# A change to a kernel

A Trainium2 kernel in raw Bass. Each change is traced through the code before it is run; then its result is given, and at the end why.

## The inputs

From the reference program:

~~~python
kernel_name = 'mk_flamingo_gated_d2_seqx_r2_a54e1a'
~~~

The reference program's inputs, by name, type and shape:

~~~text
x: float32 [8, 224, 512]
ctx_1024: float32 [8, 750, 512]
mask_BxSxS2_bf1: bool [8, 224, 750]
g_xattn: float32 [2]
g_ffn: float32 [2]
L0_xattn_Wq: float32 [512, 512]
L0_xattn_Wk: float32 [512, 512]
L0_xattn_Wv: float32 [512, 512]
L0_xattn_Wo: float32 [512, 512]
L0_ffn_w1: float32 [2048, 512]
L0_ffn_conv_w: float32 [2048, 1, 3]
L0_ffn_conv_b: float32 [2048]
L0_ffn_w2: float32 [512, 2048]
L1_xattn_Wq: float32 [512, 512]
L1_xattn_Wkv: float32 [512, 1024]
L1_xattn_Wo: float32 [512, 512]
L1_ffn_w_gate: float32 [1408, 512]
L1_ffn_w_up: float32 [1408, 512]
L1_ffn_w_down: float32 [512, 1408]
~~~

## The kernel

This version passes the check below. Parts that the changes do not touch are left out, as marked.

~~~python
from contextlib import ExitStack
import concourse.bass as bass
from concourse import mybir
F32 = mybir.dt.float32
BF16 = mybir.dt.bfloat16
I32 = mybir.dt.int32
U8 = mybir.dt.uint8
ALU = mybir.AluOpType
ACT = mybir.ActivationFunctionType
AX = mybir.AxisListType
P = 128
B, S, D, M = 8, 224, 512, 750
HALF = S // 2
KC = D // P
# ... lines 15 to 17 left out
EPS = 1e-5
MASKED = 2.0 ** 100
SPLIT_TERMS = ((0, 0), (0, 1), (1, 0))
class Chain:
    def __init__(self, eng, sem):
        self.eng, self.sem, self.base, self.k = eng, sem, 0, 0
    def link(self, ins):
        ins.then_inc(self.sem, 1)
        self.k += 1
        self.eng.wait_ge(self.sem, self.base + self.k)
    def enter_loop(self, i, per_turn):
        self.before = self.base + self.k
        self.per_turn = per_turn
        self.base, self.k = i * per_turn + self.before, 0
    def leave_loop(self, turns):
        assert self.k == self.per_turn, ("links in a turn", self.k)
        self.base, self.k = self.before + turns * self.per_turn, 0
def inverse_root(link, v, y, t):
    nc_v = link.nc.vector
    link(nc_v.tensor_scalar(v, v, EPS, None, ALU.add))
    link(nc_v.tensor_scalar(t.bitcast(I32), v.bitcast(I32), 1, None, ALU.logical_shift_right))
    link(nc_v.tensor_scalar(y.bitcast(I32), t.bitcast(I32), -1.0, float(0x5F3759DF), ALU.mult, ALU.add))
    for _ in range(3):
        link(nc_v.scalar_tensor_tensor(t, y, -0.5, y, ALU.mult, ALU.mult))
        link(nc_v.tensor_tensor(t, t, v, ALU.mult))
        link(nc_v.scalar_tensor_tensor(y, t, 1.5, y, ALU.add, ALU.mult))
# ... lines 44 to 59 left out
def cross_attention(nc, tag, x_in, x_out, ctx_t, weights, gate, masks, H):
# ... lines 61 to 68 left out
    def quarter_units(q, b):
# ... lines 70 to 84 left out
        if (b + 1).exists():
            turn = ((0, 1, 2), (3,), (4, 5), ()) if stacked else ((0, 1), (2,), (3, 4, 5), ())
# ... lines 87 to 115 left out
    with ExitStack() as ctx:
        def sb(name, shape, dt):
            return ctx.enter_context(nc.sbuf_tensor(f"{tag}_{name}", shape, dt))
# ... lines 119 to 121 left out
        def sem(name):
            sems.append(nc.alloc_semaphore(f"{tag}_{name}"))
            return sems[-1]
# ... lines 125 to 136 left out
        xin = sb("xin", [HALF, 2, D], F32)
        xn = sb("xn", [HALF, 2, D], F32)
        xnT = sb("xnT", [P, 2, KC, S], BF16)
        stats = sb("stats", [HALF, 2, 6], F32)
        mv = sb("mv", [HALF, 2, 2], F32)
        root = sb("root", [HALF, 7, 2], F32)
        bearer = sb("bearer", [HALF, 2], F32)
# ... lines 144 to 172 left out
        g_in, ctx_in, x_in_s, xres_in = sem("g_in"), sem("ctx_in"), sem("x_in"), sem("xres_in")
# ... lines 174 to 177 left out
        sp_steps = sem("sp_steps")
# ... lines 179 to 181 left out
        xn_ready = sem("xn_ready")
# ... lines 183 to 185 left out
        moments, roots = sem("moments"), sem("roots")
        sm_ready, sm_done, o_done = sem("sm_ready"), sem("sm_done"), sem("o_done")
        dve_own, pool_own = sem("dve_own"), sem("pool_own")
# ... lines 189 to 194 left out
        class Units:
# ... lines 196 to 202 left out
            def enter_loop(self, i):
                self.before = self.base + self.k
                self.base, self.k, self.start = self.before + i * (2 * self.per_row), 0, self.before
            def leave_loop(self):
                assert self.k == 2 * self.per_row, (self.k, self.per_row)
                self.base, self.k = self.before + PAIRS * 2 * self.per_row, 0
# ... lines 209 to 240 left out
        def _(sp):
# ... lines 242 to 251 left out
            def settle():
                sp.sem_inc(sp_steps, 1)
# ... lines 254 to 260 left out
            def load_x(b):
                if b.number == 0:
                    at = 0
                else:
                    at = value(b.index)
                    sp.wait_ge(xn_ready, at)
                    settle()
                sp.dma_start(xin[:, :, :], x_in[bass.ds(at, 1), :, :, :].rearrange(
                    "o s p d -> p (o s) d")).then_inc(x_in_s, 16)
# ... lines 270 to 282 left out
            def load_residual(b):
# ... lines 284 to 286 left out
                sp.dma_start(xo[:, :, :], x_in[bass.ds(at, 1), :, :, :].rearrange(
                    "o s p d -> p (o s) d")).then_inc(xres_in, 16)
# ... lines 289 to 313 left out
            def move_maxima(b, g, n_done):
                sp.wait_ge(unit_done, n_done)
                for part in range(3):
                    c0 = (0 if stacked else 8) + g * H2
                    dst = q_st[m_row + part:m_row + part + 1, b.parity, c0 * S:(c0 + H2) * S]
                    sp.dma_start(dst.rearrange("o (h s) -> o h s", h=H2),
                                 m_parts[:, g, part, :]).then_inc(m_in[g], 16)
# ... lines 321 to 354 left out
            sp.sem_inc(out_sent, 1)
# ... lines 356 to 369 left out
            walk(sp.Fori, quarter, prologue, enter, leave)
            sp.wait_ge(out_sent, B * 2 * 16 + 1)
        @block.gpsimd
        def _(pool):
            chain = Chain(pool, pool_own)
# ... lines 375 to 377 left out
            nc.gpsimd.memset(root[:, 4, :], EPS)
            nc.gpsimd.memset(root[:, 5, :], -0.5)
            chain.link(nc.gpsimd.memset(root[:, 6, :], 1.5))
            nc.gpsimd.memset(v_st[:, :, :, :, DK:DK + 1], 1.0).then_inc(preset, 1)
            def row_roots(b):
                v, y, t, half_v, eps, minus_half, three_halves = (root[:, k, :] for k in range(7))
                pool.wait_ge(moments, b.index + 1)
                if b.number != 0:
                    pool.wait_ge(xn_ready, b.index)
                chain.link(nc.gpsimd.tensor_tensor(v, mv[:, :, 1], eps, ALU.add))
                nc.gpsimd.tensor_tensor(y, v, minus_half, ALU.pow)
                chain.link(nc.gpsimd.tensor_tensor(half_v, v, minus_half, ALU.mult))
                for n in range(2):
                    chain.link(nc.gpsimd.tensor_tensor(t, y, y, ALU.mult))
                    chain.link(nc.gpsimd.tensor_tensor(t, t, half_v, ALU.mult))
                    chain.link(nc.gpsimd.tensor_tensor(t, t, three_halves, ALU.add))
                    ins = nc.gpsimd.tensor_tensor(y, y, t, ALU.mult)
                    if n == 0:
                        chain.link(ins)
                ins.then_inc(roots, 1)
            row_roots(Item(0, 0, 0))
# ... lines 399 to 406 left out
            def prologue(b):
                pool.wait_ge(preset, 4 if masks else 3)
                row_roots(b + 1)
            def quarter(q, b):
                if b.exists():
                    for h in range(q * HC, (q + 1) * HC):
                        if h == 2 * HC + HC // 2 and (b + 2).exists():
                            row_roots(b + 2)
# ... lines 415 to 420 left out
            walk(pool.Fori, quarter, prologue, lambda i: chain.enter_loop(i, 2 * 9), lambda: chain.leave_loop(PAIRS))
        @block.scalar
        def _(act):
# ... lines 424 to 499 left out
            def prologue(b):
# ... lines 501 to 503 left out
                for step in prologue_steps(b):
                    if step[0] == "heads":
                        if step[1] == 0:
# ... lines 507 to 509 left out
                    if step == ("M", 1, b):
                        split_ctx(b + 1, 0, units.k)
                    unit_hi_part(step)
# ... lines 513 to 535 left out
            walk(act.Fori, quarter, prologue, units.enter_loop, units.leave_loop)
        @block.vector
        def _(dve):
            own = Chain(dve, dve_own)
            link = Linker(nc, own)
# ... lines 541 to 548 left out
            def row_moments(b):
                dve.wait_ge(x_in_s, (b.index + 1) * 16)
                for s in range(2):
                    link(nc.vector.bn_stats(stats[:, s, :], xin[:, s, :]))
                nc.vector.memset(bearer[:, :], 0.0)
                nc.vector.bn_aggr(mv[:, 0, :], stats[:, 0, :])
                nc.vector.bn_aggr(mv[:, 1, :], stats[:, 1, :]).then_inc(moments, 1)
            def normalise(b):
                dve.wait_ge(roots, b.index + 1)
                for s in range(2):
                    ins = nc.vector.tensor_scalar(xn[:, s, :], xin[:, s, :], mv[:, s, 0:1], root[:, 1, s:s + 1],
                                                  ALU.subtract, ALU.mult)
                ins.then_inc(xn_ready, 1)
# ... lines 562 to 566 left out
            def unit_lo_part(unit):
# ... lines 568 to 572 left out
                if kind == "OP":
                    dve.wait_ge(unit_mm, n)
                    dve.wait_ge(xres_in, (b.index + 1) * 16)
                    nc.vector.scalar_tensor_tensor(xo[:, k, :], bank[0:HALF, :], tg[0:HALF, 0:1], xo[:, k, :],
                                                   ALU.mult, ALU.add).then_inc(unit_done, 1)
# ... lines 578 to 606 left out
            def maximum(b, h, s):
# ... lines 608 to 610 left out
                if masks:
# ... lines 612 to 615 left out
                    ins = nc.vector.tensor_tensor_reduce(
                        out=sm_[0:HALF, 0:2, 0:MK], in0=sm_[0:HALF, 0:2, 0:MK],
                        in1=mask_b[:, b.parity, s, :].rearrange("p (k m) -> p k m", k=2), scale=-1.0,
                        scalar=3.0e38, op0=ALU.add, op1=ALU.min, accum_out=out)
# ... lines 620 to 622 left out
            def outputs(b, g):
# ... lines 624 to 627 left out
                link(nc.vector.tensor_tensor(acc[:, :, :, 0:DK], acc[:, :, :, 0:DK], o_lo[:, :, :, :], ALU.add))
                dst = o32[:, b.parity if stacked else 0, :, g * G * DK:(g + 1) * G * DK].rearrange("p s (g d) -> p s g d", g=G)
                nc.vector.tensor_tensor(dst, acc[:, :, :, 0:DK], o_rec[:, :, :].unsqueeze(3).broadcast_to(
                    [P, 2, G, DK]), ALU.mult).then_inc(o_done, 1)
            def prologue(b):
                row_moments(b)
                normalise(b)
# ... lines 635 to 638 left out
                for step in prologue_steps(b):
                    if step == ("K", (0, 0), b):
                        row_moments(b + 1)
                        normalise(b + 1)
                    if step[0] == "heads":
                        for s in range(2):
                            maximum(b, step[1], s)
                        continue
                    if step == ("M", 1, b):
                        split_ctx(b + 1, 0)
                    unit_lo_part(step)
            def quarter(q, b):
# ... lines 651 to 653 left out
                for j in range(HC):
# ... lines 655 to 659 left out
                    if preparing and j == HC - 1:
                        normalise(b + 2)
# ... lines 662 to 667 left out
                    if preparing and j == (HC - 2) // 2:
                        row_moments(b + 2)
# ... lines 670 to 677 left out
            def enter(i):
                own.enter_loop(i, 2 * LINKS)
                units.enter_loop(i)
                his.enter_loop(i)
            def leave():
                own.leave_loop(PAIRS)
                units.leave_loop()
                his.leave_loop()
            LINKS = LINKS_PER_ROW
            walk(dve.Fori, quarter, prologue, enter, leave)
        @block.tensor
        def _(pe):
            units = Units()
            pe.sem_inc(st_ready, H)
# ... lines 692 to 703 left out
            def unit_products(unit):
# ... lines 705 to 710 left out
                if kind == "X" and k == 0:
                    pe.wait_ge(xn_ready, b.index + 1)
# ... lines 713 to 718 left out
                elif not (isinstance(n, int) and n <= 2):
# ... lines 720 to 780 left out
            def values(b, h):
                hd = b.index * H + h
                pe.wait_ge(phi_done, hd + 1)
                pe.wait_ge(plo_done, hd + 1)
                if h % G == 0 and not (b.number == 0 and h == 0):
                    pe.wait_ge(o_done, b.index * GROUPS + h // G)
                for s in range(2):
                    c0 = (s * G + h % G) * VW
                    for j in range(NJ):
                        for part, width in ((0, VW), (1, DK + 1)):
                            ins = nc.tensor.matmul(
                                ob[:, c0:c0 + width],
                                p_hl[0:MC, h % 2, part, j * S + Q0[s]:j * S + Q0[s] + P],
                                v_st[0:MC, b.parity, j, h, 0:width], start=(j == 0 and part == 0),
                                stop=(j == NJ - 1 and part == 1))
                ins.then_inc(pv_done, 1)
            def prologue(b):
                for step in prologue_steps(b):
                    if step[0] == "heads":
                        for s in range(2):
                            scores(b, step[1], s)
                    else:
                        unit_products(step)
                pe.wait_ge(preset, 4 if masks else 3)
            def quarter(q, b):
                slots = slots_of(q, b)
                for j in range(HC):
# ... lines 808 to 816 left out
                    if h < 2 and (b + -1).exists():
                        values(b + -1, H - 2 + h)
                    elif h >= 2 and b.exists():
                        values(b, h - 2)
# ... lines 821 to 828 left out
            walk(pe.Fori, quarter, prologue, units.enter_loop, units.leave_loop)
# ... lines 830 to 832 left out
def bit_ffn(nc, tag, x_in, x_out, w1T, conv_w, conv_b, w2T, gate, old_sems):
# ... lines 834 to 836 left out
    NG = FC // GC
    RING = 4
    W = F * D // P
    with ExitStack() as ctx:
        def sb(name, shape, dt):
            return ctx.enter_context(nc.sbuf_tensor(f"{tag}_{name}", shape, dt))
        def pb(name, shape, dt=F32):
            return ctx.enter_context(nc.psum_tensor(f"{tag}_{name}", shape, dt))
        def sem(name):
            return ctx.enter_context(nc.semaphore(f"{tag}_{name}"))
# ... lines 847 to 858 left out
        ident = sb("ident", [P, P], F32)
        ident_b = sb("ident_b", [P, P], BF16)
        xin = sb("xin", [HALF, 2, D], F32)
        xn = sb("xn", [HALF, 2, D], F32)
# ... lines 863 to 869 stand in the diff
        hmax = sb("hmax", [HALF, 2], F32)
        hinv = sb("hinv", [HALF, 2], F32)
        dq2 = sb("dq2", [HALF, 2], F32)
        diag = sb("diag", [HALF, 2, HALF], F32)
# ... lines 874 to 876 left out
        sB = sb("sB", [P, S], F32)
# ... lines 878 to 886 left out
        xres = sb("xres", [HALF, 2, D], F32)
# ... lines 888 to 895 left out
        small_in, x_in_s, xres_in, out_sent = sem("small_in"), sem("x_in"), sem("xres_in"), sem("out_sent")
        sp_steps, preset, gate_ready = sem("sp_steps"), sem("preset"), sem("gate_ready")
# ... lines 898 to 901 left out
        xn_ready, xq_ready, xT_ready, xqT_ready, dB_mm, dB_ready = (
            sem("xn_ready"), sem("xq_ready"), sem("xT_ready"), sem("xqT_ready"), sem("dB_mm"), sem("dB_ready"))
        up_ready, u_ready, conv_ready, th_ready, h_ready = (
            sem("up_ready"), sem("u_ready"), sem("conv_ready"), sem("th_ready"), sem("h_ready"))
        taps_ready, dq_ready = sem("taps_ready"), sem("dq_ready")
        hm_ready, hmT_ready, hinv_ready, sB_mm, sB_ready = (
# ... lines 908 to 913 stand in the diff
            with engine_loop(0, (B - 2) // 2) as i:
                if enter:
                    enter(i)
                for n in range(2):
                    turn(i * 2 + (1 + n), 1 - n)
            if leave:
                leave()
            turn(B - 1, 1)
            turn(B, 0)
        def in_range(b):
            return not isinstance(b, int) or 0 <= b < B
# ... lines 925 to 935 left out
        def _(sp):
            sp.dma_start(xin[:, :, :], x_in[0:1, :, :, :].rearrange("o s p d -> p (o s) d")).then_inc(x_in_s, 16)
            sp.dma_start(cw[:, :, :], conv_w).then_inc(cw_in, 16)
            for n, w, c in ((0, w1T, KC), (1, w2T, FC)):
                for q in range(4):
                    rows = slice(q * (w.shape[0] // 4), (q + 1) * (w.shape[0] // 4))
                    sp.dma_start(w32[:, n, q * (W // 4):(q + 1) * (W // 4)].rearrange("p (c n) -> p c n", c=c // 4),
                                 w[rows, :].rearrange("(c p) n -> p c n", p=P)).then_inc(w_in[n][q], 16)
# ... lines 944 to 969 stand in the diff
            nc.clear_and_free_semaphores(old_sems)
            nc.gpsimd.memset(ones[:, :], 1.0).then_inc(preset, 1)
            pool.wait_ge(preset, 1)
            nc.gpsimd.memset(ident[:, :], 0.0).then_inc(preset, 1)
            pool.wait_ge(preset, 2)
            nc.gpsimd.affine_select(out=ident[:, :], in_=ident[:, :], compare_op=ALU.not_equal, fill=1.0, base=0,
                                    pattern=[[-1, P]], channel_multiplier=1).then_inc(preset, 1)
# ... lines 977 to 1002 stand in the diff
            def absolute_sum(n, q, wq):
                act.wait_ge(w_in[n][q], 16)
                cols = slice(q * (W // 4), (q + 1) * (W // 4))
                nc.scalar.activation(wq[:, :, :].rearrange("p c n -> p (c n)")[:, cols], w32[:, n, cols], ACT.Abs,
                                     accum_out=part_sums[:, n, 16 + q:17 + q]).then_inc(abs_ready, 1)
            def quantise_w1(g):
                w, q = w1_piece(g)
                own.link(nc.scalar.activation(w, w, ACT.Identity, bias=round_sb[:, 0:1], scale=w_scale[:, 0:1]))
# ... lines 1011 to 1030 left out
            def turn(b, par):
                first = isinstance(b, int) and b == 0
                for g in range(NG if in_range(b) else 0):
                    n = b * NG + g
                    if first and g in (1, 2):
                        quantise_w1(ACT_W1[g + 1])
                    if first and 2 <= g < 6:
                        absolute_sum(1, g - 2, w2q)
                    if not (isinstance(b, int) and n < RING):
                        act.wait_ge(h_ready, n - RING + 1)
                    act.wait_ge(conv_ready, n + 1)
                    for c in range(GC):
                        ch = g * GC + c
                        src = conv[:, g % 2, c * S:(c + 1) * S]
                        nc.scalar.activation(t[:, g % RING, c, :], src, ACT.Identity, bias=cb[:, ch:ch + 1])
                        ins = nc.scalar.activation(th[:, g % RING, c, :], src, ACT.Tanh, scale=0.5,
                                                   bias=cb_half[:, ch:ch + 1])
                    ins.then_inc(th_ready, 1)
                    if g == 0 and in_range(b - 1):
                        row_scales(b - 1)
                if not in_range(b):
                    row_scales(b - 1)
                if in_range(b + 1):
                    prepare(b + 1)
                if first:
                    for g in range(NG):
                        act.wait_ge(w2_rounded, g + 1)
                        w, q = w2_piece(g)
                        nc.scalar.activation(q, w, ACT.Sign, bias=round_sb[:, 1:2]).then_inc(w2_ready, 1)
            def row_scales(b):
                act.wait_ge(sB_mm, b + 1)
                nc.scalar.activation(sB[:, :], sB_ps[:, 0:S], ACT.Copy).then_inc(sB_ready, 1)
# ... lines 1063 to 1074 left out
            turns(act.Fori, turn)
        @block.vector
        def _(dve):
            own = Chain(dve, dve_own)
            link = Linker(nc, own)
            def row_moments(b):
# ... lines 1081 to 1093 stand in the diff
                ins.then_inc(xn_ready, 1)
                dve.wait_ge(xn_ready, b + 1)
                link(nc.vector.tensor_reduce(amax[:, :], xn[:, :, :], AX.X, ALU.max, apply_absolute_value=True))
                link(nc.vector.tensor_scalar(amax[:, :], amax[:, :], 1e-5, None, ALU.max))
            def quantise(b):
                link(nc.vector.reciprocal(inv[:, :], amax[:, :]))
                link(nc.vector.tensor_scalar(inv[:, :], inv[:, :], 127.0, None, ALU.mult))
                for s in range(2):
                    ins = nc.vector.tensor_scalar(xn[:, s, :], xn[:, s, :], inv[:, s:s + 1], ROUND,
# ... lines 1103 to 1116 stand in the diff
                link(nc.vector.tensor_scalar(w_mean[:, n:n + 1], dB_ps[:, n:n + 1], 1.0 / (F * D), 1e-5,
                                             ALU.mult, ALU.max))
                nc.vector.reciprocal(w_scale[:, n:n + 1], w_mean[:, n:n + 1]).then_inc(scale_ready, 1)
            def quantise_w1(g):
                w, q = w1_piece(g)
                link(nc.vector.tensor_scalar(w, w, w_scale[:, 0:1], ROUND, ALU.mult, ALU.add))
                link(nc.vector.tensor_scalar(w, w, -ROUND, -1.0, ALU.add, ALU.max))
                nc.vector.tensor_scalar(q, w, 1.0, None, ALU.min).then_inc(w1_ready[0], 1)
            dve.wait_ge(w_in[0][0], 16)
            link(nc.vector.tensor_reduce(part_sums[:, 0, 0:16], w32[:, 0, 0:W // 4].rearrange(
                "p (a b) -> p a b", a=16), AX.X, ALU.add, apply_absolute_value=True))
            dve.wait_ge(abs_ready, 3)
            link(nc.vector.tensor_copy(part_sums[:, 0, 16:17], part_sums[:, 0, 0:1]))
            nc.vector.tensor_reduce(w_sum[:, 0:1], part_sums[:, 0, 1:20], AX.X, ALU.add).then_inc(sums_ready, 1)
# ... lines 1131 to 1133 left out
            def finish_group(b, par, g):
                dve.wait_ge(th_ready, b * NG + g + 1)
                nc.vector.scalar_tensor_tensor(h[:, par, g * GC:(g + 1) * GC, :], th[:, g % RING, :, :], 1.0,
                                               t[:, g % RING, :, :], ALU.add, ALU.mult).then_inc(h_ready, 1)
            def group(b, g):
                n = b * NG + g
                if not (isinstance(b, int) and n < 2):
# ... lines 1141 to 1158 left out
            def row_maxima(b, par, q):
                if q == 0:
                    dve.wait_ge(h_ready, b * NG + QH // GC)
                return nc.vector.tensor_reduce(hm[:, q, :], h[:, par, q * QH:(q + 1) * QH, :].rearrange(
                    "p c s -> p s c"), AX.X, ALU.max, apply_absolute_value=True)
            def round_hidden(b, par, q):
                dve.wait_ge(h_scaled, b * 2 + q + 1)
                part = slice(q * QH, (q + 1) * QH)
                nc.vector.tensor_scalar(hqT[:, part, :], h[:, par, part, :], ROUND, -ROUND, ALU.add,
                                        ALU.add).then_inc(hq_ready, 1)
            def add_residual(b):
                dve.wait_ge(xres_in, (b + 1) * 16)
                dve.wait_ge(out_sent, b * 32 + 1)
                for s in range(2):
                    dve.wait_ge(down_ready, b * 2 + s + 1)
                    nc.vector.scalar_tensor_tensor(xo[:, s, :], down[0:HALF, s, :], dq2[:, s:s + 1], xres[:, s, :],
                                                   ALU.mult, ALU.add).then_inc(y_ready, 1)
            def turn(b, par):
                if in_range(b):
                    dve.wait_ge(dB_ready, b + 1)
                for g in range(NG):
                    if in_range(b):
                        group(b, g)
                        if g >= 2:
                            finish_group(b, par, g - 2)
                    if in_range(b - 1):
                        if g == 0:
# ... lines 1186 to 1193 stand in the diff
                        if g == 6:
                            dve.wait_ge(abs_ready, 7)
                            nc.vector.tensor_reduce(w_sum[:, 1:2], part_sums[:, 1, 16:20], AX.X,
                                                    ALU.add).then_inc(sums_ready, 1)
# ... lines 1198 to 1218 left out
            turns(dve.Fori, turn, lambda i: own.enter_loop(i, 2 * FFN0_LINKS),
                  lambda: own.leave_loop((B - 2) // 2))
        @block.tensor
        def _(pe):
# ... lines 1223 to 1227 left out
            def prepare(b):
# ... lines 1229 to 1234 left out
                if isinstance(b, int) and b < 2:
# ... lines 1236 to 1249 left out
            def up_group(b, g):
                n = b * NG + g
                if not (isinstance(b, int) and n < 2):
                    pe.wait_ge(u_ready, n - 1)
                if isinstance(b, int) and b == 0:
# ... lines 1255 to 1261 left out
            def conv_group(b, g):
                n = b * NG + g
                if not (isinstance(b, int) and n < 2):
                    pe.wait_ge(th_ready, n - 1)
                if isinstance(b, int) and b == 0:
# ... lines 1267 to 1276 left out
            def turn(b, par):
                if in_range(b):
                    pe.wait_ge(xqT_ready, (b + 1) * 2)
                    up_group(b, 0)
                    for g in range(NG):
                        if g < NG - 1:
                            up_group(b, g + 1)
                        if g == 1 and in_range(b - 1):
                            row_scales(b - 1)
                        conv_group(b, g)
                        if g == 6 and isinstance(b, int) and b == 0:
                            pe.wait_ge(dB_ready, 1)
                            total(1)
                else:
                    row_scales(b - 1)
                if in_range(b + 1):
                    prepare(b + 1)
                if in_range(b - 1):
                    pe.wait_ge(w2_ready, NG)
                    for s in range(2):
                        for c in range(FC):
                            if s == 0 and c % QH == 0:
                                pe.wait_ge(hq_ready, (b - 1) * 2 + c // QH + 1)
                            ins = nc.tensor.matmul(down[0:HALF, s, :], hqT[:, c, s * HALF:(s + 1) * HALF],
                                                   w2q[:, c, :], start=(c == 0), stop=(c == FC - 1))
                        ins.then_inc(down_ready, 1)
                if in_range(b):
                    if in_range(b + 1):
                        pe.wait_ge(dB_ready, b + 2)
                    pe.wait_ge(hm_ready, b + 1)
                    for s in range(2):
                        ins = nc.tensor.transpose(hmT_ps[0:HALF, s * P:(s + 1) * P], hm[:, 0, s * HALF:(s + 1) * HALF],
                                                  ident[:, :])
# ... lines 1310 to 1316 stand in the diff
    return fp4_powers(link, powers, t)
def fp4_divide(link, src, scales, small, t, floor):
    nv = link.nc.vector
    blocks = [src.shape[0], src.shape[1] // 16, 16]
    link(nv.tensor_reduce(small, in_blocks(src), AX.X, ALU.max, apply_absolute_value=True))
# ... lines 1322 to 1324 left out
    link(nv.tensor_tensor(in_blocks(t), in_blocks(src), small.unsqueeze(2).broadcast_to(blocks), ALU.mult))
# ... lines 1326 to 1331 left out
def fp4_rescale(engine, dst, t, scales):
    return engine.tensor_tensor(in_blocks(dst), in_blocks(t), scales.unsqueeze(2).broadcast_to(
        [t.shape[0], t.shape[1] // 16, 16]), ALU.mult)
def fp4_ffn(nc, tag, x_in, x_out, w_gate, w_up, w_down, gate):
    F = w_gate.shape[0]
    FC = F // P
    T = B * S // P
    GROUPS = [(0, 512), (512, 512), (1024, F - 1024)]
    TR = [(0, 4), (4, 4), (8, 3)]
    NG = len(GROUPS)
    x_in = x_in.rearrange("b s p d -> (b s p) d").rearrange("(t p) d -> t p d", p=P)
    x_out = x_out.rearrange("b s p d -> (b s p) d").rearrange("(t p) d -> t p d", p=P)
    with ExitStack() as ctx:
        def sb(name, shape, dt):
            return ctx.enter_context(nc.sbuf_tensor(f"{tag}_{name}", shape, dt))
        def pb(name, shape, dt=F32):
            return ctx.enter_context(nc.psum_tensor(f"{tag}_{name}", shape, dt))
        def sem(name):
            return ctx.enter_context(nc.semaphore(f"{tag}_{name}"))
# ... lines 1351 to 1360 left out
        xin = sb("xin", [P, D], F32)
# ... lines 1362 to 1367 left out
        bearer = sb("bearer", [P, 1], F32)
        stats = sb("stats", [P, 6], F32)
        mv = sb("mv", [P, 2], F32)
        root = sb("root", [P, 7], F32)
# ... lines 1372 to 1389 left out
        g_in, x_in_s, xres_in, out_sent = sem("g_in"), sem("x_in"), sem("xres_in"), sem("out_sent")
        sp_steps, preset, gate_ready = sem("sp_steps"), sem("preset"), sem("gate_ready")
        dve_own, pool_own = sem("dve_own"), sem("pool_own")
        moments, roots = sem("moments"), sem("roots")
        xn_ready, x_scaled, xq_ready = sem("xn_ready"), sem("x_scaled"), sem("xq_ready")
        tb_mm, tb_hi, tb_done = sem("tb_mm"), sem("tb_hi"), sem("tb_done")
        gu_ready, th_ready, gated, h_made = sem("gu_ready"), sem("th_ready"), sem("gated"), sem("h_made")
        h_scaled, hq_ready = sem("h_scaled"), sem("hq_ready")
        down_ready, y_ready = sem("down_ready"), sem("y_ready")
# ... lines 1399 to 1408 left out
        def weight_blocks(n):
# ... lines 1410 to 1412 left out
            if n < 2 * NG:
                return [([view[:, f, k * P:(k + 1) * P] for f in range(m)],
                         lambda part, k=k: gu[:, n // NG, part, k, f0 * P:(f0 + m) * P]) for k in range(KC)]
            return [([view[:, k, f * P:(f + 1) * P] for k in range(KC)],
                     lambda part, f=f: wd[:, part, f0 + f, :]) for f in range(m)]
        NP = 3 * NG
        blocks_before = [sum(len(weight_blocks(m)) for m in range(n)) for n in range(NP + 1)]
        def h_use(t, g):
            late = isinstance(t, int) and t > T - 3
            return 4 * (T - 3) + 3 * (t - (T - 2)) + g + 4 if late else 4 * (t - 1) + g + 4
        def x_use(t):
            return t + 3 if isinstance(t, int) and t <= 0 else 4 * t + 3
        def turns(engine_loop, turn, enter=None, leave=None):
            turn(0, 0)
            with engine_loop(0, (T - 4) // 2) as i:
                if enter:
                    enter(i)
                for n in range(2):
                    turn(i * 2 + (1 + n), 1 - n)
            if leave:
                leave()
            for t in range(T - 3, T + 1):
                turn(t, t % 2)
        def number_known(t):
            return isinstance(t, int)
        def in_range(t):
            return not number_known(t) or 0 <= t < T
        block = ctx.enter_context(nc.Block())
        @block.sync
        def _(sp):
            for n in range(NP):
# ... lines 1444 to 1447 left out
                if n == 0:
                    sp.dma_start(g_sb[:, :], gate.partition_broadcast(P)).then_inc(g_in, 16)
                    sp.dma_start(xin[:, :], x_in[0, :, :]).then_inc(x_in_s, 16)
            for t in (1, 2):
                sp.wait_ge(xn_ready, t)
                sp.dma_start(xin[:, :], x_in[t, :, :]).then_inc(x_in_s, 16)
            sp.sem_inc(out_sent, 1)
            def turn(t, par):
                if in_range(t + 3):
                    sp.wait_ge(xn_ready, t + 3)
                    sp.sem_inc(sp_steps, 1)
                    sp.dma_start(xin[:, :], x_in[bass.ds(t + 3, 1), :, :].rearrange(
                        "o p d -> p (o d)")).then_inc(x_in_s, 16)
                if in_range(t - 1):
                    sp.wait_ge(out_sent, (t - 1) * 16 + 1)
                    sp.sem_inc(sp_steps, 1)
                    sp.dma_start(xo[:, :], x_in[bass.ds(t - 1, 1), :, :].rearrange(
                        "o p d -> p (o d)")).then_inc(xres_in, 16)
                    sp.wait_ge(y_ready, t + 1)
                    sp.sem_inc(sp_steps, 1)
                    sp.dma_start(x_out[bass.ds(t - 1, 1), :, :].rearrange("o p d -> p (o d)"),
                                 xo[:, :]).then_inc(out_sent, 16)
            turns(sp.Fori, turn)
            sp.wait_ge(out_sent, T * 16 + 1)
        @block.gpsimd
        def _(pool):
            own = Chain(pool, pool_own)
# ... lines 1475 to 1478 left out
            nc.gpsimd.memset(root[:, 4:5], EPS)
            nc.gpsimd.memset(root[:, 5:6], -0.5)
            own.link(nc.gpsimd.memset(root[:, 6:7], 1.5))
            for n in range(NP):
                pool.wait_ge(w_scaled, n + 1)
                t, p = staged(n, wt), staged(n, wp)
                if adds_on_gpsimd(n):
                    own.link(nc.gpsimd.tensor_tensor(t, t, p, ALU.add))
                own.link(nc.gpsimd.tensor_tensor(t, t, p, ALU.subtract))
                fp4_rescale(nc.gpsimd, staged(n, w32), t,
                            w_scales[:, n % 2, 0:t.shape[1] // 16]).then_inc(w_quant, 1)
            def x_root(t):
                v, y, r, half_v, eps, minus_half, three_halves = (root[:, k:k + 1] for k in range(7))
                pool.wait_ge(moments, t + 1)
                if not (number_known(t) and t == 0):
                    pool.wait_ge(xn_ready, t)
                own.link(nc.gpsimd.tensor_tensor(v, mv[:, 1:2], eps, ALU.add))
                nc.gpsimd.tensor_tensor(y, v, minus_half, ALU.pow)
                own.link(nc.gpsimd.tensor_tensor(half_v, v, minus_half, ALU.mult))
                for n in range(2):
                    own.link(nc.gpsimd.tensor_tensor(r, y, y, ALU.mult))
                    own.link(nc.gpsimd.tensor_tensor(r, r, half_v, ALU.mult))
                    own.link(nc.gpsimd.tensor_tensor(r, r, three_halves, ALU.add))
                    ins = nc.gpsimd.tensor_tensor(y, y, r, ALU.mult)
                    if n == 0:
                        own.link(ins)
                ins.then_inc(roots, 1)
            def x_round(t):
                pool.wait_ge(x_scaled, t + 1)
                own.link(nc.gpsimd.tensor_tensor(xt[:, :], xt[:, :], xp[:, :], ALU.add))
                own.link(nc.gpsimd.tensor_tensor(xt[:, :], xt[:, :], xp[:, :], ALU.subtract))
# ... lines 1510 to 1512 left out
            def h_round(t, par):
                pool.wait_ge(h_scaled, t + 1)
                own.link(nc.gpsimd.tensor_tensor(ht[:, :], ht[:, :], hp[:, :], ALU.add))
                own.link(nc.gpsimd.tensor_tensor(ht[:, :], ht[:, :], hp[:, :], ALU.subtract))
# ... lines 1517 to 1519 left out
            def turn(t, par):
                if in_range(t + 3):
                    x_root(t + 3)
                if in_range(t):
                    h_round(t, par)
                if in_range(t + 3):
                    x_round(t + 3)
# ... lines 1527 to 1529 left out
            turns(pool.Fori, turn, lambda i: own.enter_loop(i, 2 * (4 + 9)), lambda: own.leave_loop((T - 4) // 2))
        @block.scalar
        def _(act):
# ... lines 1533 to 1555 left out
            def turn(t, par):
                for g in range(NG):
                    if in_range(t - 1):
                        h_hi(t - 1, g)
                    if in_range(t + 1):
                        gate_tanh(t + 1, g)
                if in_range(t + 2):
                    x_hi(t + 2)
# ... lines 1564 to 1567 left out
            turns(act.Fori, turn)
        @block.vector
        def _(dve):
            own = Chain(dve, dve_own)
            link = Linker(nc, own)
            def w_scale(n):
# ... lines 1574 to 1579 left out
                if not adds_on_gpsimd(n):
                    link(ins)
                    ins = nc.vector.tensor_tensor(t, t, p, ALU.add)
# ... lines 1583 to 1590 left out
            def x_moments(t):
                dve.wait_ge(x_in_s, (t + 1) * 16)
                link(nc.vector.bn_stats(stats[:, :], xin[:, :]))
                nc.vector.memset(bearer[:, :], 0.0)
                nc.vector.bn_aggr(mv[:, :], stats[:, :]).then_inc(moments, 1)
            def x_normalise(t):
                dve.wait_ge(roots, t + 1)
                nc.vector.tensor_scalar(xn[:, :], xin[:, :], mv[:, 0:1], root[:, 1:2], ALU.subtract,
                                        ALU.mult).then_inc(xn_ready, 1)
            def x_scale(t):
                dve.wait_ge(xn_ready, t + 1)
# ... lines 1602 to 1609 left out
            def make_h(t, par, g):
# ... lines 1611 to 1613 left out
                nc.vector.scalar_tensor_tensor(dst, th[:, g, 0:w], 1.0, gp[:, g, 0:w], ALU.add,
# ... lines 1615 to 1622 left out
            def h_powers():
                fp4_powers(link, hp[:, :], ht[:, :]).then_inc(h_scaled, 1)
# ... lines 1625 to 1630 left out
            def turn(t, par):
                if in_range(t - 1):
                    h_lo(t - 1, 0)
                if in_range(t + 3):
                    x_moments(t + 3)
                if in_range(t):
                    h_divide(t, par)
                for g in range(NG):
                    if g < NG - 1 and in_range(t - 1):
                        h_lo(t - 1, g + 1)
                    if g == 0 and in_range(t):
                        h_powers()
                    if in_range(t + 1):
                        make_h(t + 1, 1 - par, g)
                    if g == 0 and in_range(t + 3):
                        x_normalise(t + 3)
                    if g == 1 and in_range(t + 3):
                        x_scale(t + 3)
                if in_range(t + 2):
                    x_lo(t + 2)
                if in_range(t - 1):
                    dve.wait_ge(xres_in, t * 16)
                    dve.wait_ge(down_ready, t)
                    nc.vector.scalar_tensor_tensor(xo[:, :], down[:, :], tg[:, 0:1], xo[:, :], ALU.mult,
                                                   ALU.add).then_inc(y_ready, 1)
            dve.sem_inc(y_ready, 1)
# ... lines 1657 to 1674 left out
            turns(dve.Fori, turn, lambda i: own.enter_loop(i, 2 * FFN1_LINKS),
                  lambda: own.leave_loop((T - 4) // 2))
        @block.tensor
        def _(pe):
# ... lines 1679 to 1718 left out
            def turn(t, par):
                for g in range(NG):
                    if in_range(t - 1):
                        h_transpose(t - 1, 1 - par, g)
                    if in_range(t + 1):
                        gate_up(t + 1, g)
                if in_range(t + 2):
                    x_transpose(t + 2)
                if in_range(t - 1):
                    pe.wait_ge(tb_done, h_use(t, NG - 1))
                    pe.wait_ge(y_ready, t)
                    for c in range(FC):
                        for j, (a, b) in enumerate(SPLIT_TERMS):
                            ins = nc.tensor.matmul(down[:, :], hqT[:, a, c, :], wd[:, b, c, :],
                                                   start=(c == 0 and j == 0), stop=(c == FC - 1 and j == 2))
                    ins.then_inc(down_ready, 1)
# ... lines 1735 to 1738 left out
            turns(pe.Fori, turn)
FFN1_LINKS = 13
def program(nc, x, ctx_t, mask, mask_t, g_xattn, g_ffn, Wq0T, Wk0T, Wv0T, Wo0T, w1T, conv_w, conv_b, w2T,
            Wq1, Wkv1, Wo1, w_gate, w_up, w_down, out):
    x1, x2, x3 = (nc.dram_tensor(f"x{n}", (B, 2, HALF, D), F32, kind="Internal").ap() for n in (1, 2, 3))
# ... lines 1744 to 1748 left out
def kernel(x, ctx_1024, mask_BxSxS2_bf1, g_xattn, g_ffn, L0_xattn_Wq, L0_xattn_Wk, L0_xattn_Wv, L0_xattn_Wo,
# ... lines 1750 to 1756 left out
    arrays = {
        "x": lay(np.asarray(x).reshape(B, 2, HALF, D)),
        "ctx_t": lay(np.asarray(ctx_1024).reshape(B, M, KC, P).transpose(0, 3, 2, 1)),
# ... lines 1760 to 1781 left out
    out = nc.dram_tensor("out", (B, 2, HALF, D), F32, kind="ExternalOutput").ap()
    program(nc, *args, out)
    r = run_bass_kernel_spmd(nc, [{f"in_{k}": a for k, a in arrays.items()}], core_ids=[0])
    return r.results[0]["out"].reshape(B, S, D)
~~~

## The check

Each version is built for the chip and then run in the instruction-level simulator with its race detector on. The run must end, and the outputs must be finite and agree with the reference within bounds. A version can fail by a data race, a semaphore race, a deadlock, NaN or inf, wrong values, a read of memory that it has not written, or a refusal by the build. The simulator fills memory that was never written with NaN and refuses most reads of bytes that still belong to an earlier tile.

## Change 1, to the kernel above

~~~diff
--- before.py
+++ after.py
@@ -863,7 +863,8 @@
         xq = sb("xq", [HALF, 2, D], BF16)
         stats = sb("stats", [HALF, 2, 6], F32)
         mv = sb("mv", [HALF, 2, 2], F32)
-        root = sb("root", [HALF, 3, 2], F32)
+        root = sb("root", [HALF, 7, 2], F32)
+        bearer = sb("bearer", [HALF, 2], F32)
         amax = sb("amax", [HALF, 2], F32)
         inv = sb("inv", [HALF, 2], F32)
         dq = sb("dq", [HALF, 2], F32)
@@ -908,6 +909,7 @@
             sem("hm_ready"), sem("hmT_ready"), sem("hinv_ready"), sem("sB_mm"), sem("sB_ready"))
         h_scaled, hq_ready, down_ready, y_ready = sem("h_scaled"), sem("hq_ready"), sem("down_ready"), sem("y_ready")
         dve_own, pool_own = sem("dve_own"), sem("pool_own")
+        moments, roots = sem("moments"), sem("roots")
         QH = FC // 2
         def turns(engine_loop, turn, enter=None, leave=None):
             turn(0, 0)
@@ -944,26 +946,34 @@
                 if n == 0:
                     sp.dma_start(cb[:, :], conv_b).then_inc(small_in, 16)
                     sp.dma_start(g_sb[:, :], gate.partition_broadcast(P)).then_inc(small_in, 16)
+            sp.wait_ge(xn_ready, 1)
+            sp.dma_start(xin[:, :, :], x_in[1:2, :, :, :].rearrange("o s p d -> p (o s) d")).then_inc(x_in_s, 16)
             sp.sem_inc(out_sent, 1)
             sp.sem_inc(y_ready, 1)
             def turn(b, par):
-                if in_range(b + 1):
-                    sp.wait_ge(xn_ready, b + 1)
+                if in_range(b - 1):
+                    sp.wait_ge(y_ready, (b - 1) * 2 + 1)
                     sp.sem_inc(sp_steps, 1)
-                    sp.dma_start(xin[:, :, :], x_in[bass.ds(b + 1, 1), :, :, :].rearrange(
+                    sp.dma_start(xres[:, :, :], x_in[bass.ds(b - 1, 1), :, :, :].rearrange(
+                        "o s p d -> p (o s) d")).then_inc(xres_in, 16)
+                if in_range(b + 2):
+                    sp.wait_ge(xn_ready, b + 2)
+                    sp.sem_inc(sp_steps, 1)
+                    sp.dma_start(xin[:, :, :], x_in[bass.ds(b + 2, 1), :, :, :].rearrange(
                         "o s p d -> p (o s) d")).then_inc(x_in_s, 16)
                 if not in_range(b - 1):
                     return
-                sp.wait_ge(y_ready, (b - 1) * 2 + 1)
-                sp.sem_inc(sp_steps, 1)
-                sp.dma_start(xres[:, :, :], x_in[bass.ds(b - 1, 1), :, :, :].rearrange(
-                    "o s p d -> p (o s) d")).then_inc(xres_in, 16)
                 for s in range(2):
                     sp.wait_ge(y_ready, (b - 1) * 2 + s + 2)
                     sp.sem_inc(sp_steps, 1)
                     sp.dma_start(x_out[bass.ds(b - 1, 1), s:s + 1, :, :].rearrange("o s p d -> p (o s d)"),
                                  xo[:, s, :]).then_inc(out_sent, 16)
-            turns(sp.Fori, turn)
+            turn(0, 0)
+            with sp.Fori(0, (B - 4) // 2) as i:
+                for n in range(2):
+                    turn(i * 2 + (1 + n), 1 - n)
+            for b in range(B - 3, B + 1):
+                turn(b, b % 2)
             sp.wait_ge(out_sent, B * 2 * 16 + 1)
         @block.gpsimd
         def _(pool):
@@ -977,26 +987,52 @@
             pool.wait_ge(preset, 3)
             nc.gpsimd.tensor_copy(ident_b[:, :], ident[:, :]).then_inc(preset, 1)
             pool.wait_ge(preset, 4)
+            own = Chain(pool, pool_own)
+            nc.gpsimd.memset(root[:, 4, :], EPS)
+            nc.gpsimd.memset(root[:, 5, :], -0.5)
+            own.link(nc.gpsimd.memset(root[:, 6, :], 1.5))
             nc.gpsimd.memset(round_sb[:, 0:1], ROUND)
             nc.gpsimd.memset(round_sb[:, 1:2], -ROUND)
             nc.gpsimd.memset(u[:, :, :, :], 0.0).then_inc(preset, 1)
+            def row_roots(b):
+                v, y, r, half_v, eps, minus_half, three_halves = (root[:, k, :] for k in range(7))
+                pool.wait_ge(moments, b + 1)
+                if not (isinstance(b, int) and b == 0):
+                    pool.wait_ge(xn_ready, b)
+                own.link(nc.gpsimd.tensor_tensor(v, mv[:, :, 1], eps, ALU.add))
+                nc.gpsimd.tensor_tensor(y, v, minus_half, ALU.pow)
+                own.link(nc.gpsimd.tensor_tensor(half_v, v, minus_half, ALU.mult))
+                for n in range(2):
+                    own.link(nc.gpsimd.tensor_tensor(r, y, y, ALU.mult))
+                    own.link(nc.gpsimd.tensor_tensor(r, r, half_v, ALU.mult))
+                    own.link(nc.gpsimd.tensor_tensor(r, r, three_halves, ALU.add))
+                    ins = nc.gpsimd.tensor_tensor(y, y, r, ALU.mult)
+                    if n == 0:
+                        own.link(ins)
+                ins.then_inc(roots, 1)
+            row_roots(0)
             pool.wait_ge(cw_in, 16)
             for ch in range(POOL_TAPS, FC):
                 for k in range(3):
                     ins = nc.gpsimd.tensor_scalar(taps[:, ch, k, :], ident[:, :], cw[:, ch, k:k + 1], None, ALU.mult)
                 ins.then_inc(taps_ready, 1)
+            row_roots(1)
             pool.wait_ge(scale_ready, 2)
             for g in range(NG):
                 w, _ = w2_piece(g)
                 nc.gpsimd.tensor_scalar(w, w, w_scale[:, 1:2], ROUND, ALU.mult, ALU.add).then_inc(w2_rounded, 1)
             def turn(b, par):
+                if in_range(b + 1) and not (isinstance(b, int) and b == 0):
+                    row_roots(b + 1)
                 if in_range(b - 1):
                     pool.wait_ge(sB_ready, b)
                     for q in range(2):
-                        part = h[:, 1 - par, q * QH:(q + 1) * QH, :]
-                        nc.gpsimd.tensor_tensor(part, part, sB[:, :].unsqueeze(1).broadcast_to([P, QH, S]),
-                                                ALU.mult).then_inc(h_scaled, 1)
-            turns(pool.Fori, turn)
+                        for n in range(QH // 2):
+                            part = h[:, 1 - par, q * QH + 2 * n:q * QH + 2 * n + 2, :]
+                            ins = nc.gpsimd.tensor_tensor(part, part, sB[:, :].unsqueeze(1).broadcast_to([P, 2, S]),
+                                                          ALU.mult)
+                        ins.then_inc(h_scaled, 1)
+            turns(pool.Fori, turn, lambda i: own.enter_loop(i, 2 * 9), lambda: own.leave_loop((B - 2) // 2))
         @block.scalar
         def _(act):
             own = Chain(act, act_own)
@@ -1081,13 +1117,11 @@
                 dve.wait_ge(x_in_s, (b + 1) * 16)
                 for s in range(2):
                     link(nc.vector.bn_stats(stats[:, s, :], xin[:, s, :]))
-                nc.vector.memset(root[:, 2, :], 0.0)
+                nc.vector.memset(bearer[:, :], 0.0)
                 nc.vector.bn_aggr(mv[:, 0, :], stats[:, 0, :])
-                link(nc.vector.bn_aggr(mv[:, 1, :], stats[:, 1, :]))
-                link(nc.vector.tensor_copy(root[:, 0, :], mv[:, :, 1]))
-            def row_roots(b):
-                inverse_root(link, root[:, 0, :], root[:, 1, :], root[:, 2, :])
+                nc.vector.bn_aggr(mv[:, 1, :], stats[:, 1, :]).then_inc(moments, 1)
             def normalise(b):
+                dve.wait_ge(roots, b + 1)
                 for s in range(2):
                     ins = nc.vector.tensor_scalar(xn[:, s, :], xin[:, s, :], mv[:, s, 0:1], root[:, 1, s:s + 1],
                                                   ALU.subtract, ALU.mult)
@@ -1103,14 +1137,14 @@
                                                   ALU.mult, ALU.add)
                 link(ins)
                 nc.vector.tensor_scalar(xq[:, :, :], xn[:, :, :], -ROUND, None, ALU.add).then_inc(xq_ready, 1)
-            PREPARE = (row_moments, row_roots, normalise, quantise)
+            PREPARE = {1: row_moments, 3: normalise, 4: quantise}
             def row_factors():
                 link(nc.vector.tensor_scalar(dq[:, :], amax[:, :], w_mean[0:HALF, 0:1], None, ALU.mult))
                 for s in range(2):
                     ins = nc.vector.tensor_scalar(diag[:, s, :], ident[0:HALF, 0:HALF], dq[:, s:s + 1], None,
                                                   ALU.mult)
                 ins.then_inc(dq_ready, 1)
-            for step in PREPARE:
+            for step in PREPARE.values():
                 step(0)
             def mean_and_scale(n):
                 dve.wait_ge(total_ready, n + 1)
@@ -1186,8 +1220,8 @@
                             row_scales(b - 1)
                         if g in (NG - 3, NG - 1):
                             round_hidden(b - 1, 1 - par, 0 if g == NG - 3 else 1)
-                    if 1 <= g <= len(PREPARE) and in_range(b + 1):
-                        PREPARE[g - 1](b + 1)
+                    if g in PREPARE and in_range(b + 1):
+                        PREPARE[g](b + 1)
                     if isinstance(b, int) and b == 0:
                         if g in (0, 1):
                             quantise_w1(2 * g + 4)
@@ -1310,7 +1344,7 @@
                     ins.then_inc(hmT_ready, 1)
             prepare(0)
             turns(pe.Fori, turn)
-FFN0_LINKS = 28
+FFN0_LINKS = 14
 STEP = 1.5 * 2.0 ** 22
 def fp4_scale(link, src, scales, small, powers, t, floor):
     fp4_divide(link, src, scales, small, t, floor)
~~~

### Trace

1. Hunks in order.
- SBUF: `root` grows from [HALF,3,2] to [HALF,7,2], and `bearer` [HALF,2] is new.
- Semaphores: `moments` and `roots` are new.
- SP: it preloads x[1], then loads x[b+2] in turn b, issues the `xres` load first, and has its own loop of (B-4)//2 trips.
- Pool: it gains constants in `root`, a `Chain` on `pool_own`, `row_roots`, and h scaling in pieces of two chunks.
- DVE: it loses `inverse_root`, `row_moments` increments `moments`, and `normalise` waits on `roots`.
- `PREPARE` becomes a dict {1,3,4}, and `FFN0_LINKS` goes from 28 to 14.

2. Space and names. Per partition `root` is 56 bytes against 24, and `bearer` adds 8; growth is negligible. `moments` and `roots` are created before any engine body. `own` on Pool is built on `pool_own`, already allocated and not used by any printed old Pool line. Two more semaphores join this stage; the full count is not printed.

3. SP loads of x. x[0] gives `x_in_s` 16. `sp.wait_ge(xn_ready, 1)` then x[1] gives 32. Turn 0 waits `xn_ready` 2 and loads x[2], giving 48. The loop covers (8-4)//2 = 2 trips, b = 1..4, loading x[3]..x[6]. The tail runs b = 5, 6, 7, 8; b = 5 loads x[7], and b = 6 gives b+2 = 8, out of range. Eight loads in total, each row once. DVE waits `(b + 1) * 16`, so row 7 needs 128, which is met. Is `xin` overwritten early? x[b+2] waits `xn_ready` b+2, which means normalise(b+1) has finished; bn_stats of that row precedes it and is linked. Only one load is in flight on `x_in_s`, so no partial counts mix.

4. SP `xres` and outputs. Turn 1 waits `y_ready` 1, supplied by `sp.sem_inc(y_ready, 1)`, and loads row 0. Turn b waits (b-1)*2+1, which is met when both halves of add_residual(b-2) are done, so `xres` is free. Output waits are (b-1)*2+2 and +3, as before. Turn 8 stores row 7, giving 16 stores and `out_sent` 257, equal to B*2*16+1.

5. Could SP block on `xn_ready` b+2 while DVE needs something later in SP's turn b? normalise(b+1) is at g = 3 of DVE turn b and needs x[b+1], issued in SP turn b-1. The residual of row b-1 needs PE's `down`, which is issued late in PE turn b, and its `xres` load now precedes the x wait. Row b-1's stores follow that residual. The call site of add_residual is in left-out lines, but its own `xres_in` demand is served earlier than before. No cycle appears.

6. Pool start. Constants 4 and 5 are followed by `own.link` on row 6. Each Q7 core works its own partitions in order, and an instruction completes only when all cores are done, so waiting for the last memset covers the other two. `preset` still gets one increment from the `u` memset, so its numbering holds. row_roots(0) waits `moments` 1, from DVE's straight-line step before any weight wait. DVE's `roots` wait is then served, and `xn_ready` 1 releases SP.

7. row_roots(1) sits after all Pool taps, before `scale_ready` 2. It waits `moments` 2, from DVE turn 0 at g = 1, which needs x[1] and whatever taps the groups use; those taps are already issued. DVE's g = 3 waits `roots` 2. The second `sums_ready` follows at g = 6, and then Pool's w2 rounding. Order consistent.

8. Pool turns. The loop uses the common `turns`: 3 trips, b = 1..6, giving row_roots 2..7; turn 0 is excluded, and turns 7 and 8 fail in_range. Total 8 calls. Links per call: v, half_v, four in n = 0, three in n = 1, so 9; two rows give 18, matching `2 * 9`. `leave_loop((B - 2) // 2)` uses 3, the same as the trips.

9. Does row_roots(b+1), now ahead of the h scaling, deadlock with `round_hidden`? It needs `moments` b+2, produced at g = 1 of DVE turn b. `round_hidden` waits `h_scaled` at g = NG-3. The printed pieces index up to 6 and `g == 6` is a group, so NG >= 7 and NG-3 >= 4. At equal g = 4 only quantise would follow; moments and normalise come earlier. Pool therefore reaches the scaling.

10. Hazards on `root` and `mv`. Pool rewrites y for row b after `xn_ready` b, so normalise(b-1) has read it. y's last product carries `roots`, and normalise(b-1) waited for it, covering write after write. y by `pow` is not linked itself, but half_v behind it is, on the same cores and partitions. `mv` for row b+1 is written after normalise(b), which waited `roots` b+1, after Pool's read of `mv[:, :, 1]`.

11. The removed DVE link after the second bn_aggr: who covers the read of `mv` by normalise? The Trainium skill's Vector engine page warns that the pipeline flush does not protect a same-engine read of a [P,1] scalar. Here `moments` is attached to the second bn_aggr, Pool waits on it, and DVE waits on `roots`; the first bn_aggr precedes it in the strict FIFO. This closes through `dve.wait_ge(roots, b + 1)`. bn_stats are still linked. `bearer` is read by nobody.

12. DVE count. Old moments: 4 links; new: 2. inverse_root: 3 + 3*3 = 12. The removal is 14, and 28-14 = 14. Groups 1, 3 and 4 keep their former places for the remaining steps.

13. h scaling. Weight quarters are split as `(c p)` with p = P over F/4 rows, so FC is a multiple of 4 and QH is even; QH//2 pieces of two cover it. The broadcast is [P,2,S], matching each part. `h_scaled` rises once per half on the last piece; every core finishes earlier pieces first. The pieces are disjoint, and `sB` is rewritten only after `hinv` of the next row, behind round_hidden in DVE order.

14. Values. half_v = -0.5v, r = 1.5 - 0.5*v*y*y, y*r: Newton for v^-0.5 with v = var + EPS. The operands are same-shape fp32 SBUF tensors, with the same instruction forms as the attention stage. v is positive, so `pow` stays finite.

15. Weighing. No fault was found. The riskiest access is the read of `root[:, 1, s:s+1]` and `mv` across engines, closed by `dve.wait_ge(roots, b + 1)` one way and `pool.wait_ge(xn_ready, b)` the other. Residual risk lies in the unprinted semaphore total and in SP's differing trip count, which no printed line ties to other engines. The forecast is that it passes.

Verdict before the run: it passes the check (chance of passing: 91 in 100).

### Result

The version passed the check. It also gave the right result on a Trainium2 chip.

## Why change 1 passed

A near version deadlocked:

~~~text
DeadlockException: Deadlock detected!
simulate(): machine quiescent with 47 timeline(s) still parked — deadlock:
  core 0 I-7497: parked on SemWait { wait: SyncWait { sync_type: semaphore, id: 165, ant_name: Some("f0_xn_ready"), wait_mode: sem_ge_imm, wait_value: Some(2), wait_reg: None }, receive_overhead_ns: 0 }
  core 0 I-7686: parked on SemWait { wait: SyncWait { sync_type: semaphore, id: 156, ant_name: Some("f0_scale_ready"), wait_mode: sem_ge_imm, wait_value: Some(2), wait_reg: None }, receive_overhead_ns: 35 }
[cut]
~~~

From that version to this one:

~~~diff
--- before.py
+++ after.py
@@ -1017,4 +1017,5 @@
                     ins = nc.gpsimd.tensor_scalar(taps[:, ch, k, :], ident[:, :], cw[:, ch, k:k + 1], None, ALU.mult)
                 ins.then_inc(taps_ready, 1)
+            row_roots(1)
             pool.wait_ge(scale_ready, 2)
             for g in range(NG):
@@ -1022,5 +1023,5 @@
                 nc.gpsimd.tensor_scalar(w, w, w_scale[:, 1:2], ROUND, ALU.mult, ALU.add).then_inc(w2_rounded, 1)
             def turn(b, par):
-                if in_range(b + 1):
+                if in_range(b + 1) and not (isinstance(b, int) and b == 0):
                     row_roots(b + 1)
                 if in_range(b - 1):
~~~

The easiest break was a cycle through row 1's roots. In turn 0, DVE runs `row_moments(1)` at g = 1 and `normalise(1)` at g = 3, where it waits for `roots` 2. The second `sums_ready`, which leads to `scale_ready` 2, comes only at g = 6 of that same turn. Pool must therefore produce the second `roots` increment before its own `pool.wait_ge(scale_ready, 2)`. The added `row_roots(1)` stands directly above that wait, and `not (isinstance(b, int) and b == 0)` keeps turn 0 from doing row 1 twice.

The near version left row 1 to `turn(0, 0)`, behind that wait. Its message shows a wait on `f0_scale_ready` for 2, likely Pool's (I-7686), and one on `f0_xn_ready` for 2 (I-7497), likely SP's before loading x[2]. The second `xn_ready` needs `normalise(1)`, which needs the roots that Pool had not computed. DVE's own park on `roots` is in the cut part, so it is inferred. The rule comes from the code: each engine runs its program in order, and a wait blocks everything behind it.

The trace in hindsight. The forecast was right. Step 7 decided it: it places `row_roots(1)` before `scale_ready` 2, with `roots` 2 needed at g = 3 and `sums_ready` at g = 6. It did not spell out the cycle that the opposite order makes, and step 15 ranked the `root` and `mv` reads as riskier. The recounts hold: 8 loads, 128 on `x_in_s`, 257 on `out_sent`, 8 calls of `row_roots`, 18 links per trip, and 28 - 14 = 14. Steps 5 and 13 lean on left-out lines for the residual and the hidden scale. The pass settles the doubt over the semaphore total and SP's shorter loop.

To carry over. When a computation moves to another engine, check that each first-turn result its consumer needs is issued before any wait on that engine which depends on the consumer going further. A peeled first call also needs a guard where a turn would otherwise repeat it.
